# A change to a kernel

A Trainium2 kernel in raw Bass. Each change is traced through the code before it is run; then its result is given, and at the end why.

## The inputs

The reference program's inputs, by name, type and shape:

~~~text
L0_attn_x: float32 [4, 512, 256]
L0_attn_W_K: float32 [16, 128, 256]
L0_attn_W_Q: float32 [16, 128, 256]
L0_attn_W_V: float32 [16, 128, 256]
L0_attn_W_O: float32 [256, 2048]
L0_ffn_weight: float32 [256, 256]
L0_ffn_bias: float32 [256]
L1_attn_in_proj_w: float32 [256, 8512]
L1_attn_conv_w: float32 [4352, 4]
L1_attn_conv_b: float32 [4352]
L1_attn_dt_bias: float32 [64]
L1_attn_A_log: float32 [64]
L1_attn_D_param: float32 [64]
L1_attn_norm_w: float32 [4096]
L1_attn_out_proj_w: float32 [4096, 256]
L1_ffn_gate_w: float32 [704, 256]
L1_ffn_up_w: float32 [704, 256]
L1_ffn_down_w: float32 [256, 704]
L1_ffn_gate_s: float32 [704]
L1_ffn_up_s: float32 [704]
L1_ffn_down_s: float32 [256]
~~~

## The kernel

This version passes the check below. Parts that the changes do not touch are left out, as marked.

~~~python
from contextlib import ExitStack
import concourse.bass as bass
from concourse import mybir
F32 = mybir.dt.float32
BF16 = mybir.dt.bfloat16
F32R = mybir.dt.float32r
ALU = mybir.AluOpType
ACT = mybir.ActivationFunctionType
AX_X = mybir.AxisListType.X
P = 128
EPS = 1e-5
TAPS = 4
def two_layers(nc, x, wqkv, wo_t, w0, b0, w_pair, w_out, w_bc, w_dt, conv_par, dt_bias, a_log,
               d_col, norm_col, gate_t, up_t, down_t, gate_s, up_s, down_s, out):
    NB, S, D = x.shape
    NH = wqkv.shape[0]
    NT = S // P
    KT = D // P
    NPAIR = w_pair.shape[0]
    MH = dt_bias.shape[0]
    HD = P // 2
    F = gate_t.shape[2]
    FT = -(-F // P)
    FR = F - (FT - 1) * P
    SCALE = float(P) ** -0.5
    W = NT * P
    assert FT == 6 and 2 * MH == P and W == 512 and D == 256 and NH % 2 == 0 and NPAIR % 2 == 0 and NT == 4
    P_AT = {3: 0, 2: 512, 0: 896, 1: 1024}
    PT_AT = {0: 0, 1: 512, 3: 896, 2: 1024}
    NP = 1280
    with ExitStack() as ctx:
        def sb(name, shape, dt=F32):
            return ctx.enter_context(nc.sbuf_tensor(name, shape, dt))
        def sem(name):
            return ctx.enter_context(nc.semaphore(name))
        bank = [ctx.enter_context(nc.psum_tensor(f"bank{i}", [P, 512], F32)) for i in range(3)]
        both = ctx.enter_context(nc.psum_tensor("both", [P, 1024], F32))
        bank += [both[:, 0:512], both[:, 512:1024]]
        bank += [ctx.enter_context(nc.psum_tensor(f"bank{i}", [P, 512], F32)) for i in range(5, 8)]
# ... lines 40 to 43 left out
        after = sb("after", [P, P])
# ... lines 45 to 143 left out
        s_q_done = sem("q_done")
        s_v_done = sem("v_done")
        s_k_done = sem("k_done")
        s_q_ev = sem("q_ev")
        s_k_ev = sem("k_ev")
        s_v_ev = sem("v_ev")
# ... lines 150 to 152 left out
        s_exp_done = sem("exp_done")
# ... lines 154 to 158 left out
        s_pt_a = sem("pt_a")
        s_pt_b = sem("pt_b")
        s_pt_c = sem("pt_c")
        s_z_done = sem("z_done")
        s_z_ev = sem("z_ev")
# ... lines 164 to 187 left out
        s_gate_ready = sem("gate_ready")
        s_span = sem("span")
        s_mix_exp = sem("mix_exp")
        s_mix_ready = sem("mix_ready")
# ... lines 192 to 194 left out
        s_xdt_ready = sem("xdt_ready")
        s_xw_ready = sem("xw_ready")
        s_state_done = sem("state_done")
        s_state_ev = sem("state_ev")
# ... lines 199 to 202 left out
        s_hid_ready = sem("hid_ready")
# ... lines 204 to 224 left out
        s_q_hi = sem("q_hi")
# ... lines 226 to 255 left out
        w_fetched, out_fetched = (s_w_fetched0, s_w_fetched1), (s_out_fetched0, s_out_fetched1)
        qkv_split = nc.dram_tensor("qkv_split", [NH, P, 2, 3 * D], F32, kind="Internal").ap()
        pair_split = nc.dram_tensor("pair_split", [NPAIR, P, 2, 2 * D], F32, kind="Internal").ap()
        cum_rows = nc.dram_tensor("cum_rows", [NB, MH, W], F32, kind="Internal").ap()
        out_split = nc.dram_tensor("out_split", [NPAIR, P, D], F32, kind="Internal").ap()
        def first(b):
            return isinstance(b, int) and b == 0
        def head_w(par):
            return w_r[:, par, :, :, :, :].rearrange("p i m k e -> p i (m k e)").bitcast(F32)
        def pair_w(par):
            return w_r[:, par, :, 0:2, :, :].rearrange("p i m k e -> p i (m k e)").bitcast(F32)
        def value_w(par):
            return w_r[:, par, :, 2, :, :].rearrange("p i k e -> p i (k e)").bitcast(F32)
        def head_kept(h):
            return qkv_split[bass.ds(h, 1), :, :, :].rearrange("h p i w -> p (h i) w")
        def pair_kept(n):
            return pair_split[bass.ds(n, 1), :, :, :].rearrange("h p i w -> p (h i) w")
        def out_kept(n):
            return out_split[bass.ds(n, 1), :, :].rearrange("h p w -> p (h w)")
        PE_CREDITS = ((s_z_done, 1), (s_state_done, 1), (s_off_done, 1), (s_projected, 2), (s_ss_done, 1))
        ACT_CREDITS = ((s_exp_done, 1), (s_state_ev, 1), (s_mix_exp, 2))
        DVE_CREDITS = ((s_k_ev, 1), (s_v_ev, 1), (s_pt_a, 1), (s_pt_b, 1), (s_z_ev, 1), (s_x2_done, 1), (s_gate_ready, 1),
# ... lines 278 to 280 left out
        POOL_CREDITS = ((s_squared, 1), (s_w_ready, 2), (s_stored, 32))
        SLOTS = NH + NPAIR
        def v_half(bk):
            return bank[bk][:].rearrange("p (t a e) -> p a t e", t=NT // 2, a=2)
        block = ctx.enter_context(nc.Block())
        FFN_BANKS = ((3, 4), (5, 7))
        N_EARLY, N_LATE = 8, 9
        NCONST = 8
        @block.sync
        def _(sp):
# ... lines 291 to 302 left out
            def x_load(b):
                sp.wait_ge(s_x2_done, b * NT + 1)
                sp.dma_start(x_sb[:], x[bass.ds(b, 1), :, :].rearrange("b (t p) d -> p (b t) d", p=P)).then_inc(s_x_in, 16)
            def head_load(h, par):
                sp.wait_ge(s_w_ready, h + 1)
                sp.dma_start(raw[:, par, :], wqkv[bass.ds(h, 1), :, :].rearrange("h p w -> p (h w)")).then_inc(w_in[par], 16)
            def pair_load(n, par):
                sp.wait_ge(s_w_ready, NH + n + 1)
                sp.dma_start(raw[:, par, 0:2 * D], w_pair[bass.ds(n, 1), :, :].rearrange("h p w -> p (h w)")).then_inc(w_in[par], 16)
            def out_load(n, par):
                sp.wait_ge(s_out_ready, n + 1)
                sp.dma_start(raw_out[:, par, :], w_out[bass.ds(n, 1), :, :].rearrange("h p d -> p (h d)")).then_inc(out_in[par], 16)
            def head_save(h, par):
                sp.wait_ge(s_w_ready, h + 3)
                sp.dma_start(head_kept(h), head_w(par)).then_inc(w_saved[par], 16)
            def pair_save(n, par):
                sp.wait_ge(s_w_ready, NH + n + 3)
                sp.dma_start(pair_kept(n), pair_w(par)).then_inc(w_saved[par], 16)
            def out_save(n, par):
                sp.wait_ge(s_out_ready, n + 3)
                sp.dma_start(out_kept(n), wo_n[:, par, :]).then_inc(out_saved[par], 16)
            def qk_fetch(h, par):
                sp.dma_start(pair_w(par), head_kept(h)[:, :, 0:2 * D]).then_inc(w_fetched[par], 16)
            def v_fetch(h, par):
                sp.dma_start(value_w(par), head_kept(h)[:, :, 2 * D:3 * D]).then_inc(v_fetched[par], 16)
            def pair_fetch(n, par):
                sp.dma_start(pair_w(par), pair_kept(n)).then_inc(w_fetched[par], 16)
            def out_fetch(b, n, par):
                sp.wait_ge(s_projected, b * NPAIR + n + 1)
                sp.dma_start(wo_n[:, par, :], out_kept(n)).then_inc(out_fetched[par], 16)
            def next_heads(b, par):
                sp.wait_ge(s_w_used, b * NPAIR + NPAIR - 1 + par)
                if par == 1:
                    sp.wait_ge(s_xn_lo, (b * 2 + 3) * KT)
                    sp.dma_start(xn_r[:].bitcast(F32), xn_next.bitcast(F32)).then_inc(s_xn_copied, 16)
                qk_fetch(par, par)
                v_fetch(par, par)
            def cum_save(b):
                sp.wait_ge(s_cum_ev, b + 1)
                sp.dma_start(cum_rows[bass.ds(b, 1), :, :].rearrange("b h w -> h (b w)"), neg_cum[0:MH, :]).then_inc(s_cum_saved, 16)
                sp.wait_ge(s_cum_saved, b * 16 + 16)
            def spread_load(b, n, par):
                if isinstance(n, int) and n < 2:
                    sp.wait_ge(s_mix_exp, b * NPAIR + n + 1)
                else:
                    sp.wait_ge(s_grow_ev, b * NPAIR + n - 1)
                sp.dma_start(spread[:, par, :], cum_rows[bass.ds(b, 1), bass.ds(n * 2, 2), :].rearrange("b h w -> b (h w)")
                             .to_broadcast([P, 2 * W])).then_inc(spread_in[par], 16)
            def store(b):
                for half in range(2):
                    sp.wait_ge(s_y_done, b * 2 + half + 3)
                    sp.dma_start(out[bass.ds(b, 1), half * 2 * P:(half + 1) * 2 * P, :].rearrange("b (t p) d -> p (b t) d", p=P),
                                 x2[:, half * 2:half * 2 + 2, :]).then_inc(s_stored, 16)
# ... lines 356 to 431 left out
        def _(pool):
# ... lines 433 to 451 left out
            def rstd_of(g, t0, t1):
                pool.wait_ge(s_ln_var, g + 1)
                pool.tensor_tensor(rstd[:, t0:t1], var_eps[:, t0:t1], minus_half[:, t0:t1], ALU.pow).then_inc(s_ln_rstd, 1)
            def split_low(slot, par, width):
                pool.wait_ge(s_w_hi, slot + 1)
                pool.tensor_tensor(w_r_flat[par][1][:, 0:width], raw[:, par, 0:width],
                                   w_r_flat[par][0][:, 0:width].bitcast(F32), ALU.subtract).then_inc(s_w_ready, 1)
            def weigh_x(b, n, par):
                N = b * NPAIR + n
                pool.wait_ge(s_xdt_ready, N + 2)
                pool.wait_ge(s_state_done, N + 1)
                pool.tensor_tensor(x_w.rearrange("p c (h q) -> p c h q", h=2),
                                   x_dt[:, par, 0:NT - 1, :].rearrange("p c (h q) -> p c h q", h=2),
                                   dec[:, 0:NT - 1, bass.ds(n * 2, 2)].unsqueeze(3).to_broadcast([P, NT - 1, 2, HD]),
                                   ALU.mult).then_inc(s_xw_ready, 1)
            def weigh_c(b, n, par):
                pool.wait_ge(s_grow_ev, b * NPAIR + n + 1)
                pool.tensor_tensor(c_grow[:, par, :, :], c_grow[:, par, :, :],
                                   c_t[:, P:W].unsqueeze(1).to_broadcast([P, 2, W - P]), ALU.mult).then_inc(s_c_grow, 1)
            def carry_states(b, n):
                N = b * NPAIR + n
                pool.wait_ge(s_state_ev, N + 2)
                for c in range(1, NT - 1):
                    if c > 1:
                        pool.wait_ge(s_carried, N * 4 + c * 2 - 2)
                    pool.tensor_tensor(carry[:].rearrange("p (h q) -> p h q", h=2),
                                       state[:, c - 1, :].rearrange("p (h q) -> p h q", h=2),
                                       dec[:, NT - 2 + c, bass.ds(n * 2, 2)].unsqueeze(2).to_broadcast([P, 2, HD]),
                                       ALU.mult).then_inc(s_carried, 1)
                    pool.wait_ge(s_carried, N * 4 + c * 2 - 1)
                    pool.tensor_tensor(state[:, c, :], state[:, c, :], carry[:], ALU.add).then_inc(s_carried, 1)
            def add_squares(b, n):
                N = b * NPAIR + n
                pool.wait_ge(s_squared, N + 2)
                pool.wait_ge(s_summed, N + b + 1)
                pool.tensor_tensor(sumsq[:], sumsq[:], square, ALU.add).then_inc(s_summed, 1)
            def normalised(b, begin=False):
                rstd_of(b * 3, 0, NT)
                if not begin:
                    x_bias(b)
            def x_bias(b):
                pool.wait_ge(s_late, 16 * N_LATE)
                pool.wait_ge(s_ln_xn, b * 3 + 1)
                pool.tensor_tensor(x_sb[:], x_sb[:], b0_bc[:].unsqueeze(1).to_broadcast([P, NT, D]), ALU.add).then_inc(s_x_bias, 1)
            def xn_low(k, dst, d):
                pool.wait_ge(s_xn_hi, k + 1)
                pool.tensor_tensor(dst[:, 1, d, :], xn_t[:, d, :], dst[:, 0, d, :].bitcast(F32), ALU.subtract).then_inc(s_xn_lo, 1)
            def sequence(b, last):
# ... lines 500 to 512 left out
                if not last:
                    normalised(b + 1)
                def pair(n, par, ahead, before=2):
                    if before > 1:
                        add_squares(b, n - 2)
                    weigh_x(b, n, par)
                    if ahead and first(b):
                        split_low(NH + n + 2, par, 2 * D)
                    weigh_c(b, n, par)
                    carry_states(b, n)
                    if not last and before == 1:
                        xn_low(b * 2 + 2, xn_next, 0)
                    if not last and not ahead and par == 0:
                        xn_low(b * 2 + 2, xn_next, 1)
# ... lines 527 to 538 left out
                pool.tensor_tensor(rms[:], ms_eps[:], minus_half[:], ALU.pow).then_inc(s_rms_ready, 1)
            normalised(0, begin=True)
            for h in range(2):
                split_low(h, h, 3 * D)
            x_bias(0)
            sequence(0, False)
            with pool.Fori(1, NB - 1) as b:
                sequence(b, False)
            sequence(NB - 1, True)
        @block.tensor
        def _(pe):
# ... lines 550 to 552 left out
            def mm3(out, w, m, start, stop, **kw):
                for i, (a, b) in enumerate(((0, 1), (1, 0), (0, 0))):
                    ins = mm(out, lhsT=w(a), rhs=m(b), start=(start and i == 0), stop=(stop and i == 2), **kw)
                return ins
            pe.wait_ge(s_consts, NCONST)
            def turn_norm(g, tiles, banks):
                pe.wait_ge(s_ln_xn, g + 1)
                for d in range(KT):
                    for t in tiles:
                        ins = pe.transpose(bank[banks[d]][:, t * P:(t + 1) * P], xn[:, t, d * P:(d + 1) * P], ident[:])
                return ins
            def project(o, par, m, lows=None, src=xn_r):
                for k in range(KT):
                    if lows is not None:
                        pe.wait_ge(s_xn_lo, lows + k + 1)
                    ins = mm3(o, lambda i: w_r[:, par, i, m, k, :], lambda i: src[:, i, k, :], k == 0, k == KT - 1)
                return ins
            def w_wait(b, slot, par):
                if first(b):
                    pe.wait_ge(s_w_ready, slot + 3)
                else:
                    pe.wait_ge(w_fetched[par], ((b - 1) * SLOTS + slot - par + 2) * 8)
            def project_qk(b, h, par, lows=None, src=xn_r):
                N = b * NH + h
                w_wait(b, h, par)
                pe.wait_ge(s_v_ev, N + 1 - par)
                project(bank[0][:], par, 0, lows, src).then_inc(s_q_done, 1)
                pe.wait_ge(s_k_ev, N + 1)
                project(bank[1][:], par, 1, src=src).then_inc(s_k_done, 1)
            def project_v(b, j, par, bk):
                if first(b):
                    pe.wait_ge(s_w_ready, j + 4 - par)
                else:
                    for half in range(2):
                        pe.wait_ge(v_fetched[half], ((b - 1) * NH + j - par + 2) * 8)
                pe.wait_ge(s_q_ev, b * NH + j + 1)
                for x in range(NT // 2):
                    t = par * (NT // 2) + x
                    for k in range(KT):
                        ins = mm3(bank[bk][:, x * D:(x + 1) * D].rearrange("p (a e) -> p a e", a=2),
                                  lambda i: xn_r[:, i, k, t * P:(t + 1) * P], lambda i: w_r[:, :, i, 2, k, :], k == 0, k == KT - 1)
                ins.then_inc(s_v_done, 1)
            def score(b, h, par):
                N = b * NH + h
                pe.wait_ge(s_q_ev, N + 1)
                pe.wait_ge(s_k_ev, N + 2)
                pe.wait_ge(s_exp_done, N + 1)
                for q, bk, at in ((3, 2, 0), (2, 3, 0), (0, 3, 384), (1, 4, 0)):
                    w = (q + 1) * P
                    mm3(bank[bk][:, at:at + w], lambda i: q_r[:, i, q * P:(q + 1) * P], lambda i: k_r[:, i, 0:w], True,
                        True).then_inc(s_scores_done, 1)
            def turn_probs(b, h, par):
                N = b * NH + h
                pe.wait_ge(s_norm_done, N + 1)
                pe.wait_ge(s_y_done, b * 2 + 2)
                pe.wait_ge(s_pt_a, N + 1)
                if par == 0:
                    pe.wait_ge(s_v_ev, N + 2)
                for q in range(NT):
                    ins = pe.transpose(bank[5][:, q * P:(q + 1) * P], prob[:, par, P_AT[q]:P_AT[q] + P], ident[:])
                ins.then_inc(s_turned_a, 1)
                pe.wait_ge(s_pt_b, N + 1)
                for k, q in ((1, 1), (1, 2), (1, 3), (3, 3)):
                    at = PT_AT[k] - PT_AT[1] + (q - k) * P
                    ins = pe.transpose(bank[6][:, at:at + P], prob[:, par, P_AT[q] + k * P:P_AT[q] + (k + 1) * P], ident[:])
                ins.then_inc(s_turned_b, 1)
                pe.wait_ge(s_z_ev, N + 1)
                for q in (2, 3):
                    ins = pe.transpose(bank[7][:, (q - 2) * P:(q - 1) * P], prob[:, par, P_AT[q] + 2 * P:P_AT[q] + 3 * P], ident[:])
                ins.then_inc(s_turned_c, 1)
            def weigh_values(b, h, par):
                N = b * NH + h
                pe.wait_ge(s_pt_a, N + 2)
                pe.wait_ge(s_pt_b, N + 2)
                pe.wait_ge(s_pt_c, N + 1)
                pe.wait_ge(s_v_ev, N + 3 - par)
                for k in range(NT):
                    ins = mm3(bank[7][:, k * P:W], lambda i: v_r[:, par, i, k, :], lambda i: prob_r[:, i, PT_AT[k]:PT_AT[k] + W - k * P],
                              k == 0, True, skip_group_check=True)
                ins.then_inc(s_z_done, 1)
            def out_tile(banks, t):
                return bank[banks[t // 2]][:, (t % 2) * D:(t % 2 + 1) * D]
            def out_heads(t, heads):
                for h in heads:
                    mm(bank[t][:, 0:D], lhsT=z_t[:, h, t * P:(t + 1) * P], rhs=wo_sb[:, h, :], start=(h == 0), stop=False)
            def turn_w0():
                pe.wait_ge(s_setup_dve, 3)
                for o in range(KT):
                    for k in range(KT):
                        ins = pe.transpose(bank[5][:, k * D + o * P:k * D + (o + 1) * P], w0_sb[:, o, k * P:(k + 1) * P], ident[:])
                ins.then_inc(s_setup_pe, 1)
                pe.wait_ge(s_setup_dve, 4)
            def attention_out(b):
                for t, begun in ((2, 0), (0, NH - 2), (1, NH - 2), (3, 0)):
                    out_heads(t, range(begun, NH - 2))
                    pe.wait_ge(s_z_ev, (b + 1) * NH + 1)
                    out_heads(t, range(NH - 2, NH))
                    if first(b) and t == 2:
                        turn_w0()
                    for k in range(KT):
                        ins = mm(bank[t][:, 0:D], lhsT=xn_t[:, k, t * P:(t + 1) * P], rhs=w0_t[:, k, :],
                                 start=False, stop=(k == KT - 1))
                    ins.then_inc(s_attn_out, 1)
            def ffn_hidden(b, f):
                m = P if f < FT - 1 else FR
                pe.wait_ge(s_ffn_hid, b * FT + f + 1)
                for w, bk, done in ((gw_sb, FFN_BANKS[f % 2][0], s_ffn_gate), (uw_sb, FFN_BANKS[f % 2][1], s_ffn_up)):
                    for k in range(KT):
                        ins = mm(bank[bk][0:m, :], lhsT=w[:, k, f * P:f * P + m], rhs=xn_t[:, k, :], start=(k == 0), stop=(k == KT - 1))
                    ins.then_inc(done, 1)
            def ffn_down(b):
                pe.wait_ge(s_ffn_hid, (b + 1) * FT + 2)
                for t in range(NT):
                    for f in range(FT):
                        m = P if f < FT - 1 else FR
                        ins = mm(out_tile(FFN_BANKS[1], t), lhsT=f_hid[0:m, f, t * P:(t + 1) * P], rhs=dw_sb[0:m, f, :],
                                 start=(f == 0), stop=(f == FT - 1))
                ins.then_inc(s_ffn_out, 1)
            def mamba_start(b):
# ... lines 672 to 704 left out
                pe.wait_ge(s_cb_ev, b + 1)
                project_x(b, 0, 0)
                ffn_hidden(b, 3)
                ffn_hidden(b, 4)
                ffn_hidden(b, 5)
                pe.wait_ge(s_b_ev, b + 1)
                project_gate(b, 0, 0)
                pe.wait_ge(s_dec_ready, b + 1)
                pe.wait_ge(s_cum_t_ready, b + 1)
                ffn_down(b)
                project_x(b, 1, 1)
            def project_x(b, n, par):
                N = b * NPAIR + n
                w_wait(b, NH + n, par)
                pe.wait_ge(s_taps_done, N + b * 2 + 2)
                project(bank[1][:], par, 1).then_inc(s_xc_done, 1)
            def project_gate(b, n, par):
                pe.wait_ge(s_gate_ready, b * NPAIR + n + 1)
                pe.wait_ge(s_xdt_half, b * NPAIR + n + 1)
                project(bank[0][:], par, 0).then_inc(s_w_used, 1)
            def turn_x(b, n, par):
                N = b * NPAIR + n
                pe.wait_ge(s_conv_silu, N + b * 2 + 4)
                pe.wait_ge(s_gate_ready, N + 2)
                for bk, t0 in ((0, 0), (2, 2)):
                    for t in (t0, t0 + 1):
                        ins = pe.transpose(bank[bk][:, t * P:(t + 1) * P], xs[:, par, t * P:(t + 1) * P], ident[:])
                    ins.then_inc(s_x_turned, 1)
            def make_states(b, n, par):
                N = b * NPAIR + n
                pe.wait_ge(s_xw_ready, N + 1)
                pe.wait_ge(s_state_ev, N + 1)
                for c in range(NT - 1):
                    ins = mm(bank[2][:, c * P:(c + 1) * P], lhsT=b_sb[:, c, :], rhs=x_w[:, c, :], start=True, stop=True)
                ins.then_inc(s_state_done, 1)
            def off_block(b, n, par):
                N = b * NPAIR + n
                pe.wait_ge(s_carried, (N + 1) * 4)
                pe.wait_ge(s_c_grow, N + 1)
                for c in range(1, NT):
                    for h in range(2):
                        ins = mm(bank[5][h * HD:(h + 1) * HD, c * P:(c + 1) * P], lhsT=state[:, c - 1, h * HD:(h + 1) * HD],
                                 rhs=c_grow[:, par, h, (c - 1) * P:c * P], start=False, stop=True, skip_group_check=True)
                ins.then_inc(s_off_done, 1)
            def in_block(b, n, par):
                N = b * NPAIR + n
                pe.wait_ge(s_mix_ready, N + 2)
                pe.wait_ge(s_xdt_ready, N + 2)
                pe.wait_ge(s_hid_ready, N + 1)
                for c in range(NT):
                    for h in range(2):
                        ins = mm(bank[5][h * HD:(h + 1) * HD, c * P:(c + 1) * P], lhsT=x_dt[:, par, c, h * HD:(h + 1) * HD],
                                 rhs=mix[:, par, h, c * P:(c + 1) * P], start=(c == 0), stop=(c == 0), skip_group_check=True)
            def project_out(b, n, par, begin, last):
                N = b * NPAIR + n
                pe.wait_ge(s_hid_ready, N + 2)
                if first(b):
                    pe.wait_ge(s_out_ready, n + 3)
                else:
                    pe.wait_ge(out_fetched[par], (N - NPAIR - par + 2) * 8)
                for t in range(NT):
                    ins = mm(out_tile((6, 7), t), lhsT=hid[:, t * P:(t + 1) * P], rhs=wo_n[:, par, :],
                             start=begin and t % 2 == 0, stop=last, skip_group_check=True)
                ins.then_inc(s_projected, 1)
            def first_qk(b):
                project_qk(b, 0, 0, lows=b * 2 * KT, src=xn_r if first(b) else xn_next)
            def sequence(b, last):
                def head(h, par, more):
                    if more:
                        project_qk(b, h + 1, 1 - par)
                    turn_probs(b, h, par)
                    if par == 0:
                        project_v(b, h + 1, 1, 0)
                    if more:
                        score(b, h + 1, 1 - par)
                    weigh_values(b, h, par)
                    if more and par == 1:
                        project_v(b, h + 1, 0, 5)
                with pe.Fori(0, NH // 2 - 1) as i:
# ... lines 784 to 786 left out
                pe.wait_ge(s_late, 16 * N_LATE)
                pe.wait_ge(s_v_ev, (b + 1) * NH + 1)
                pe.wait_ge(s_z_ev, (b + 1) * NH - 1)
                out_heads(0, range(NH - 2))
                turn_probs(b, NH - 1, 1)
                pe.wait_ge(s_k_ev, (b + 1) * NH + 1)
                out_heads(1, range(NH - 2))
                weigh_values(b, NH - 1, 1)
# ... lines 795 to 800 left out
                turn_x(b, 0, 0)
                pe.wait_ge(s_res_ready, b + 1)
                if not last:
                    turn_norm(b * 3 + 3, range(NT), (6, 7)).then_inc(s_ln_turned, 1)
                def pair(n, par, more, ahead, before=2):
                    if before > 0:
                        turn_x(b, n, par)
                        off_block(b, n - 1, 1 - par)
                    if not more and not last:
                        pe.wait_ge(s_xdt_half, (b + 1) * NPAIR + 1)
                        pe.wait_ge(s_taps_done, (b + 1) * (NPAIR + 2))
                        first_qk(b + 1)
                    if more:
                        project_gate(b, n + 1, 1 - par)
                    make_states(b, n, par)
                    in_block(b, n, par)
                    if before > 0:
                        project_out(b, n - 1, 1 - par, isinstance(n, int) and n == 1, False)
                    if ahead:
                        project_x(b, n + 2, par)
                pair(0, 0, True, True, before=0)
                if not last:
                    pe.wait_ge(s_ln_xnt, b * 2 + 3)
                    pe.wait_ge(s_xnt_half, b * 2 + 3)
                pair(1, 1, True, True, before=1)
                with pe.Fori(1, NPAIR // 2 - 1) as i:
                    for par in range(2):
                        pair(i * 2 + par, par, True, True)
                pair(NPAIR - 2, 0, True, False)
                pair(NPAIR - 1, 1, False, False)
                if not last:
                    pe.wait_ge(s_xn_copied, (b + 1) * 16)
                    project_v(b + 1, 0, 0, 0)
                off_block(b, NPAIR - 1, 1)
                if not last:
                    pe.wait_ge(s_state_ev, (b + 1) * NPAIR + 1)
                    score(b + 1, 0, 0)
                    pe.wait_ge(s_v_ev, (b + 1) * NH + 2)
                project_out(b, NPAIR - 1, 1, False, True)
                pe.wait_ge(s_summed, (b + 1) * (NPAIR + 1) - (1 if last else 0))
                pe.wait_ge(s_hid_ready, (b + 1) * NPAIR + 1)
                if last:
                    pe.wait_ge(s_squared, (b + 1) * NPAIR + 1)
                for t in range(NT):
                    ins = mm(bank[5][:, t:t + 1], lhsT=sumsq[:, t * P:(t + 1) * P], rhs=ones[:, 0:1], start=True, stop=not last)
                    if last:
                        ins = mm(bank[5][:, t:t + 1], lhsT=square[:, t * P:(t + 1) * P], rhs=ones[:, 0:1], start=False, stop=True)
                ins.then_inc(s_ss_done, 1)
            turn_norm(0, range(NT), (6, 7)).then_inc(s_ln_turned, 1)
            first_qk(0)
            project_v(0, 0, 0, 0)
            score(0, 0, 0)
            pe.wait_ge(s_v_ev, 2)
            sequence(0, False)
            with pe.Fori(1, NB - 1) as b:
                sequence(b, False)
            sequence(NB - 1, True)
        @block.scalar
        def _(act):
            for free, n in ACT_CREDITS:
                act.sem_inc(free, n)
            A = act.activation
            def copy_out(dst, src, done):
                A(dst, src, ACT.Copy).then_inc(done, 1)
            def high_out(dst, src, ready, count, done):
                act.wait_ge(ready, count)
                A(dst, src, ACT.Copy).then_inc(done, 1)
            def qk_high(b, h):
                N = b * NH + h
                act.wait_ge(s_q_done, N + 1)
                A(q_r[:, 0, :], bank[0][:], ACT.Copy, scale=SCALE).then_inc(s_q_hi, 1)
                high_out(k_r[:, 0, :], bank[1][:], s_k_done, N + 1, s_k_hi)
            def v_high(b, j, par, bk):
                high_out(v_r[:, :, 0, par * 2:par * 2 + 2, :], v_half(bk), s_v_done, b * NH + j + 1, s_v_hi)
            def w_high(slot, par, width):
                act.wait_ge(w_in[par], (slot - par + 2) * 8)
                if not isinstance(slot, int) or slot > 1:
                    act.wait_ge(w_saved[par], (slot - par) * 8)
                A(w_r_flat[par][0][:, 0:width], raw[:, par, 0:width], ACT.Copy).then_inc(s_w_hi, 1)
            def exps(b, h, par):
                N = b * NH + h
                for j, (q, bk, at) in enumerate(((3, 2, 0), (2, 3, 0), (0, 3, 384), (1, 4, 0))):
                    w = (q + 1) * P
                    act.wait_ge(s_max_done, N * NT + (j + 1 if bk != 3 else 3))
                    ins = A(prob[:, par, P_AT[q]:P_AT[q] + w], bank[bk][:, at:at + w], ACT.Exp,
                            bias=neg_max[:, par, q:q + 1], accum_out=total[:, par, q:q + 1])
                ins.then_inc(s_exp_done, 1)
            def probs_high(b, h):
                N = b * NH + h
                act.wait_ge(s_z_done, N + 1)
                high_out(prob_r[:, 0, 0:512], bank[5][:], s_turned_a, N + 1, s_pt_a_hi)
                high_out(prob_r[:, 0, 512:1024], bank[6][:], s_turned_b, N + 1, s_pt_b_hi)
                high_out(prob_r[:, 0, 1024:NP], bank[7][:, 0:256], s_turned_c, N + 1, s_pt_c_hi)
            def xn_high(k, dst):
                act.wait_ge(s_ln_xnt, k + 1)
                act.wait_ge(s_xnt_half, k + 1)
                A(dst[:, 0, :, :], xn_t[:], ACT.Copy).then_inc(s_xn_hi, 1)
            def out_high(n, par):
                act.wait_ge(out_in[par], (n - par + 2) * 8)
                act.wait_ge(s_projected, n + 1)
                if not isinstance(n, int) or n > 1:
                    act.wait_ge(out_saved[par], (n - par) * 8)
                A(wo_n[:, par, :], raw_out[:, par, :], ACT.Copy, scale=norm_sb[:, bass.ds(n, 1)]).then_inc(s_out_ready, 1)
            def squares(b, n):
                N = b * NPAIR + n
                act.wait_ge(s_hid_ready, N + 2)
                act.wait_ge(s_summed, N + b + 1)
                A(square, hid, ACT.Square).then_inc(s_squared, 1)
            def gate_tanh(b, n, par):
                N = b * NPAIR + n
                act.wait_ge(s_w_used, b * NPAIR + n + 1)
                act.wait_ge(s_gate_ready, N + 1)
                A(gate_th[:], bank[0][:], ACT.Tanh, scale=0.5).then_inc(s_gate_tanh, 1)
            def tap_now(k, ch, src):
                act.wait_ge(s_conv_silu, k + 1)
                A(conv_acc[:], src, ACT.Identity, bias=conv_sb[:, ch, TAPS:TAPS + 1],
                  scale=conv_sb[:, ch, TAPS - 1:TAPS]).then_inc(s_tap0, 1)
            def conv_tanh(k, over):
                act.wait_ge(s_taps_done, k + 1)
                A(over[:], conv_acc[:], ACT.Tanh).then_inc(s_conv_tanh, 1)
            def pair_conv_start(b, n):
                act.wait_ge(s_xc_done, b * NPAIR + n + 1)
                tap_now(b * (NPAIR + 2) + 2 + n, n if isinstance(n, int) else bass.ds(n, 1), bank[1][:])
            def ffn_tanh(b, f):
                m = P if f < FT - 1 else FR
                act.wait_ge(s_ffn_gate, b * FT + f + 1)
                act.wait_ge(s_ffn_silu, b * FT + f + 1)
                A(f_th[0:m, f % 2, :], bank[FFN_BANKS[f % 2][0]][0:m, :], ACT.Tanh, scale=gs_sb[0:m, f:f + 1]).then_inc(s_ffn_tanh, 1)
            def xn_half(k, bk):
                act.wait_ge(s_ln_turned, k + 1)
                copy_out(xn_t[:, 0, :], bank[bk][:], s_xnt_half)
            def sequence(b, last):
                def head(h, par, more, ahead):
                    if more:
                        qk_high(b, h + 1)
# ... lines 936 to 957 left out
                K = b * (NPAIR + 2)
# ... lines 959 to 986 left out
                def spans(n, par):
                    N = b * NPAIR + n
                    act.wait_ge(spread_in[par], (N - par + 2) * 8)
                    act.wait_ge(s_mix_exp, N + 1)
                    for h in range(2):
                        for c in range(NT):
                            ins = A(span[par][:, h, c * P:(c + 1) * P], spread[:, par, h * W + c * P:h * W + (c + 1) * P], ACT.Relu,
                                    bias=cum_t[:, c, bass.ds(n * 2 + h, 1)])
                    ins.then_inc(s_span, 1)
                def growth(n, par):
                    A(c_grow[:, par, :, :], spread[:, par, :].rearrange("p (h w) -> p h w", h=2)[:, :, P:W], ACT.Exp,
                      scale=-1.0).then_inc(s_grow_ev, 1)
                def mixes(n, par):
                    N = b * NPAIR + n
                    act.wait_ge(s_span, N + 1)
                    act.wait_ge(s_mix_ready, N + 1)
                    A(both[:], span[par].rearrange("p h w -> p (h w)"), ACT.Exp, scale=-1.0).then_inc(s_mix_exp, 1)
                act.wait_ge(s_cum_t_ready, b + 1)
# ... lines 1005 to 1010 left out
                def pair(n, par, more, ahead, begin=False):
                    N = b * NPAIR + n
                    if more:
                        pair_conv_start(b, n + 1)
                    if ahead and first(b):
                        act.wait_ge(s_w_used, N + 1)
                        w_high(NH + n + 2, par, 2 * D)
                    elif not ahead and not last and par == 1:
                        qk_high(b + 1, 0)
                    if more:
                        spans(n + 1, 1 - par)
                        gate_tanh(b, n + 1, 1 - par)
                    act.wait_ge(s_state_done, N + 2)
                    act.wait_ge(s_off_done, N + 1)
                    copy_out(state[:].rearrange("p c q -> p (c q)"), bank[2][:, 0:W - P], s_state_ev)
                    if more:
                        mixes(n + 1, 1 - par)
                        act.wait_ge(s_state_ev, N + 2)
                        conv_tanh(K + n + 3, bank[2])
                        growth(n + 1, 1 - par)
                    if not begin:
                        squares(b, n - 1)
                    if first(b):
                        out_high(n, par)
# ... lines 1035 to 1060 left out
        def _(dve):
# ... lines 1062 to 1066 left out
            def low_of(dst, src, high, ready, count, done):
                dve.wait_ge(ready, count)
                tt(dst, src, high.bitcast(F32), ALU.subtract).then_inc(done, 1)
            def ln_stats(g, src, tiles):
                for t in tiles:
                    ins = dve.bn_stats(stats[:, t, :], src[:, t, :])
                ins.then_inc(s_ln_stats, 1)
                dve.wait_ge(s_ln_stats, g * 2 + 1)
                dve.memset(spacer[:], 0.0)
                for t in tiles:
                    ins = dve.bn_aggr(meanvar[:, t, :], stats[:, t, :])
                ins.then_inc(s_ln_stats, 1)
                dve.wait_ge(s_ln_stats, g * 2 + 2)
                ts(var_eps[:, tiles[0]:tiles[-1] + 1], meanvar[:, tiles[0]:tiles[-1] + 1, 1:2].rearrange("p t o -> p (t o)"),
                   EPS, None, ALU.add).then_inc(s_ln_var, 1)
            def ln_apply(g, src, tiles):
                dve.wait_ge(s_ln_rstd, g + 1)
                for t in tiles:
                    ins = ts(xn[:, t, :], src[:, t, :], meanvar[:, t, 0:1], rstd[:, t:t + 1], ALU.subtract, ALU.mult)
                ins.then_inc(s_ln_xn, 1)
            def ln_out(k, bk):
                dve.wait_ge(s_ln_turned, k + 1)
                dve.tensor_copy(xn_t[:, 1, :], bank[bk][:]).then_inc(s_ln_xnt, 1)
            def qk_low(b, h):
                N = b * NH + h
                dve.wait_ge(s_q_hi, N + 1)
                stt(out=q_r[:, 1, :], in0=bank[0][:], scalar=SCALE, in1=q_r[:, 0, :].bitcast(F32), op0=ALU.mult, op1=ALU.subtract).then_inc(s_q_ev, 1)
                low_of(k_r[:, 1, :], bank[1][:], k_r[:, 0, :], s_k_hi, N + 1, s_k_ev)
            def v_low(b, j, par, bk):
                low_of(v_r[:, :, 1, par * 2:par * 2 + 2, :], v_half(bk), v_r[:, :, 0, par * 2:par * 2 + 2, :],
                       s_v_hi, b * NH + j + 1, s_v_ev)
            def probs_low(b, h):
                N = b * NH + h
                for lo, up, bk, ready, done in ((0, 512, 5, s_pt_a_hi, s_pt_a), (512, 1024, 6, s_pt_b_hi, s_pt_b), (1024, NP, 7, s_pt_c_hi, s_pt_c)):
                    low_of(prob_r[:, 1, lo:up], bank[bk][:, 0:up - lo], prob_r[:, 0, lo:up], ready, N + 1, done)
            def maxima(b, h, par):
                N = b * NH + h
                tiles = ((3, 2, 0), (2, 3, 0), (0, 3, 384), (1, 4, 0))
                def mask(j):
                    q, bk, at = tiles[j]
                    dve.wait_ge(s_scores_done, N * NT + (j + 1 if bk != 3 else 3))
                    diag = bank[bk][:, at + q * P:at + (q + 1) * P]
                    tt(diag, diag, causal_bf[:], ALU.add).then_inc(s_masked, 1)
                def maximum(j):
                    q, bk, at = tiles[j]
                    dve.wait_ge(s_masked, N * NT + j + 1)
                    dve.tensor_reduce(neg_max[:, par, q:q + 1], bank[bk][:, at:at + (q + 1) * P], AX_X, ALU.max,
                                      negate=True).then_inc(s_max_done, 1)
# ... lines 1115 to 1122 left out
            def normalise(b, h, par):
                N = b * NH + h
                dve.wait_ge(s_exp_done, N + 2)
                dve.reciprocal(inv_total[:, par, :], total[:, par, :]).then_inc(s_inv_done, 1)
                dve.wait_ge(s_inv_done, N + 1)
                for q in range(NT):
                    pr = prob[:, par, P_AT[q]:P_AT[q] + (q + 1) * P]
                    ins = ts(pr, pr, inv_total[:, par, q:q + 1], None, ALU.mult)
                ins.then_inc(s_norm_done, 1)
            def pair_gate(b, n, par):
                N = b * NPAIR + n
                dve.wait_ge(s_gate_tanh, N + 1)
                stt(out=gate[:, par, :], in0=gate_th[:], scalar=1.0, in1=bank[0][:], op0=ALU.add, op1=ALU.mult).then_inc(s_gate_ready, 1)
            def conv_tap(k, ch, src, back):
                dve.wait_ge((s_tap0, s_tap1, s_tap2)[back - 1], k + 1)
                stt(out=conv_acc[:, back:W], in0=src[:, 0:W - back], scalar=conv_sb[:, ch, TAPS - 1 - back:TAPS - back],
                    in1=conv_acc[:, back:W], op0=ALU.mult, op1=ALU.add).then_inc((s_tap1, s_tap2, s_taps_done)[back - 1], 1)
            def conv_taps(k, ch, src):
                for back in range(1, TAPS):
                    conv_tap(k, ch, src, back)
            def conv_end(k, dst, over):
                dve.wait_ge(s_conv_tanh, k + 1)
                stt(out=dst, in0=over[:], scalar=1.0, in1=conv_acc[:], op0=ALU.add, op1=ALU.mult).then_inc(s_conv_silu, 1)
            def ffn_hid(b, f):
                m = P if f < FT - 1 else FR
                o, u = FFN_BANKS[f % 2]
                N = b * FT + f
                dve.wait_ge(s_ffn_tanh, N + 1)
                dve.wait_ge(s_ffn_hid, N + 1)
                stt(out=f_silu[0:m, f % 2, :], in0=f_th[0:m, f % 2, :], scalar=1.0, in1=bank[o][0:m, :], op0=ALU.add, op1=ALU.mult).then_inc(s_ffn_silu, 1)
                dve.wait_ge(s_ffn_silu, N + 3)
                dve.wait_ge(s_ffn_up, N + 1)
                stt(out=f_hid[0:m, f, :], in0=bank[u][0:m, :], scalar=us_sb[0:m, f:f + 1], in1=f_silu[0:m, f % 2, :], op0=ALU.mult, op1=ALU.mult).then_inc(s_ffn_hid, 1)
            def wide(t):
                return t[:].rearrange("p t h -> p (t h)")
            def first_layernorm(b):
                dve.wait_ge(s_x_in, (b + 1) * 16)
                ln_stats(b * 3, x_sb, range(NT))
                ln_apply(b * 3, x_sb, range(NT))
# ... lines 1162 to 1183 left out
            def sequence(b, last):
                def head(h, par, more):
                    N = b * NH + h
# ... lines 1187 to 1194 left out
                    dst = z_t[:, h, :] if isinstance(h, int) else z_t[:, bass.ds(h, 1), :].rearrange("p h w -> p (h w)")
                    dve.tensor_copy(dst, bank[7][:]).then_inc(s_z_ev, 1)
                    if more:
                        normalise(b, h + 1, 1 - par)
# ... lines 1199 to 1221 left out
                K = b * (NPAIR + 2)
# ... lines 1223 to 1260 left out
                def tail(n, par):
                    N = b * NPAIR + n
                    def base():
                        dve.wait_ge(s_off_done, N + 2)
                        stt(out=bank[5][:], in0=xs[:, par, :], scalar=d_sb[:, n:n + 1] if isinstance(n, int) else d_sb[:, bass.ds(n, 1)],
                            in1=bank[5][:], op0=ALU.mult, op1=ALU.add).then_inc(s_base_done, 1)
                    def gated():
                        dve.wait_ge(s_base_done, N + 2)
                        dve.wait_ge(s_squared, N + 1)
                        dve.wait_ge(s_projected, N + 2)
                        tt(hid, bank[5][:], gate[:, par, :], ALU.mult).then_inc(s_hid_ready, 1)
                    return base, gated
                def mixed(n, par):
                    dve.wait_ge(s_mix_exp, b * NPAIR + n + 3)
                    tt(mix[:, par, :, :], both[:].rearrange("p (h w) -> p h w", h=2),
                              cb[:].rearrange("p t i -> p (t i)").unsqueeze(1).to_broadcast([P, 2, W]), ALU.mult).then_inc(s_mix_ready, 1)
                def pair(n, par, more, begin=False):
                    N = b * NPAIR + n
                    ch = n + 1 if isinstance(n, int) else bass.ds(n + 1, 1)
                    if not begin:
                        weighted(n, par)
                        base, gated = tail(n - 1, 1 - par)
                        base()
                        gated()
                    if more:
                        conv_taps(K + n + 3, ch, bank[1])
                        if not begin:
                            dve.wait_ge(s_hid_ready, N + 1)
                        pair_gate(b, n + 1, 1 - par)
                        conv_end(K + n + 3, xs[:, 1 - par, :], bank[2])
                        mixed(n + 1, 1 - par)
                    elif not last:
                        qk_low(b + 1, 0)
                def weighted(n, par):
                    N = b * NPAIR + n
                    for half, (bk, t0) in enumerate(((0, 0), (2, 2))):
                        dve.wait_ge(s_x_turned, N * 2 + half + 1)
                        tt(x_dt[:, par, t0:t0 + 2, :].rearrange("p t (h q) -> p t h q", h=2),
                           bank[bk][:].rearrange("p (t h q) -> p t h q", t=NT, h=2)[:, t0:t0 + 2, :, :],
                           dt_sb[:, t0:t0 + 2, bass.ds(n * 2, 2)].unsqueeze(3).to_broadcast([P, 2, 2, HD]),
                           ALU.mult).then_inc((s_xdt_half, s_xdt_ready)[half], 1)
                weighted(0, 0)
                mixed(0, 0)
# ... lines 1304 to 1343 left out
def kernel(**inputs):
# ... lines 1345 to 1348 left out
    def tiles(w_t):
        return w_t.reshape(-1, P, w_t.shape[1]).transpose(1, 0, 2)
    NH, DH, D = a["L0_attn_W_Q"].shape
# ... lines 1352 to 1356 left out
    both = np.stack([w_in[:, 0:inner], w_in[:, inner:2 * inner]])
    both = both.reshape(2, D // P, P, pairs, P).transpose(3, 2, 0, 1, 4)
    conv = np.concatenate([a["L1_attn_conv_w"], a["L1_attn_conv_b"][:, None]], axis=1)
    F = a["L1_ffn_gate_w"].shape[0]
    ft = -(-F // P)
    def column(v):
        c = np.zeros((ft * P,), v.dtype)
        c[:F] = v
        return c.reshape(ft, P).T
# ... lines 1366 to 1390 left out
    for name, v in arrays.items():
        v = np.ascontiguousarray(v)
        fed[f"in_{name}"] = v
        aps[name] = nc.dram_tensor(f"in_{name}", v.shape, mybir.dt.from_np(v.dtype), kind="ExternalInput").ap()
    aps["out"] = nc.dram_tensor("out_0", arrays["x"].shape, F32, kind="ExternalOutput").ap()
# ... lines 1396 to 1398 left out
~~~

## The check

Each version is built for the chip and then run in the instruction-level simulator with its race detector on. The run must end, and the outputs must be finite and agree with the reference within bounds. A version can fail by a data race, a semaphore race, a deadlock, NaN or inf, wrong values, a read of memory that it has not written, or a refusal by the build. The simulator fills memory that was never written with NaN and refuses most reads of bytes that still belong to an earlier tile.

## Change 1, to the kernel above

~~~diff
--- before.py
+++ after.py
@@ -576,8 +576,8 @@
                 N = b * NH + h
                 w_wait(b, h, par)
                 pe.wait_ge(s_v_ev, N + 1 - par)
+                pe.wait_ge(s_k_ev, N + 1)
                 project(bank[0][:], par, 0, lows, src).then_inc(s_q_done, 1)
-                pe.wait_ge(s_k_ev, N + 1)
                 project(bank[1][:], par, 1, src=src).then_inc(s_k_done, 1)
             def project_v(b, j, par, bk):
                 if first(b):
@@ -585,18 +585,19 @@
                 else:
                     for half in range(2):
                         pe.wait_ge(v_fetched[half], ((b - 1) * NH + j - par + 2) * 8)
-                pe.wait_ge(s_q_ev, b * NH + j + 1)
+                if par == 1:
+                    pe.wait_ge(s_q_ev, b * NH + j + 1)
                 for x in range(NT // 2):
                     t = par * (NT // 2) + x
                     for k in range(KT):
                         ins = mm3(bank[bk][:, x * D:(x + 1) * D].rearrange("p (a e) -> p a e", a=2),
                                   lambda i: xn_r[:, i, k, t * P:(t + 1) * P], lambda i: w_r[:, :, i, 2, k, :], k == 0, k == KT - 1)
                 ins.then_inc(s_v_done, 1)
-            def score(b, h, par):
+            def score(b, h, par, begin=False):
                 N = b * NH + h
-                pe.wait_ge(s_q_ev, N + 1)
                 pe.wait_ge(s_k_ev, N + 2)
-                pe.wait_ge(s_exp_done, N + 1)
+                if begin:
+                    pe.wait_ge(s_exp_done, N + 1)
                 for q, bk, at in ((3, 2, 0), (2, 3, 0), (0, 3, 384), (1, 4, 0)):
                     w = (q + 1) * P
                     mm3(bank[bk][:, at:at + w], lambda i: q_r[:, i, q * P:(q + 1) * P], lambda i: k_r[:, i, 0:w], True,
@@ -605,27 +606,24 @@
                 N = b * NH + h
                 pe.wait_ge(s_norm_done, N + 1)
                 pe.wait_ge(s_y_done, b * 2 + 2)
-                pe.wait_ge(s_pt_a, N + 1)
                 if par == 0:
                     pe.wait_ge(s_v_ev, N + 2)
                 for q in range(NT):
                     ins = pe.transpose(bank[5][:, q * P:(q + 1) * P], prob[:, par, P_AT[q]:P_AT[q] + P], ident[:])
                 ins.then_inc(s_turned_a, 1)
-                pe.wait_ge(s_pt_b, N + 1)
                 for k, q in ((1, 1), (1, 2), (1, 3), (3, 3)):
                     at = PT_AT[k] - PT_AT[1] + (q - k) * P
                     ins = pe.transpose(bank[6][:, at:at + P], prob[:, par, P_AT[q] + k * P:P_AT[q] + (k + 1) * P], ident[:])
                 ins.then_inc(s_turned_b, 1)
-                pe.wait_ge(s_z_ev, N + 1)
                 for q in (2, 3):
                     ins = pe.transpose(bank[7][:, (q - 2) * P:(q - 1) * P], prob[:, par, P_AT[q] + 2 * P:P_AT[q] + 3 * P], ident[:])
                 ins.then_inc(s_turned_c, 1)
             def weigh_values(b, h, par):
                 N = b * NH + h
-                pe.wait_ge(s_pt_a, N + 2)
-                pe.wait_ge(s_pt_b, N + 2)
-                pe.wait_ge(s_pt_c, N + 1)
-                pe.wait_ge(s_v_ev, N + 3 - par)
+                if par == 0:
+                    pe.wait_ge(s_v_ev, N + 3)
+                else:
+                    pe.wait_ge(s_pt_c, N + 1)
                 for k in range(NT):
                     ins = mm3(bank[7][:, k * P:W], lambda i: v_r[:, par, i, k, :], lambda i: prob_r[:, i, PT_AT[k]:PT_AT[k] + W - k * P],
                               k == 0, True, skip_group_check=True)
@@ -713,13 +711,15 @@
                 pe.wait_ge(s_cum_t_ready, b + 1)
                 ffn_down(b)
                 project_x(b, 1, 1)
-            def project_x(b, n, par):
+            def project_x(b, n, par, waited=False):
                 N = b * NPAIR + n
-                w_wait(b, NH + n, par)
+                if not waited:
+                    w_wait(b, NH + n, par)
                 pe.wait_ge(s_taps_done, N + b * 2 + 2)
                 project(bank[1][:], par, 1).then_inc(s_xc_done, 1)
             def project_gate(b, n, par):
-                pe.wait_ge(s_gate_ready, b * NPAIR + n + 1)
+                if isinstance(n, int) and n == 0:
+                    pe.wait_ge(s_gate_ready, b * NPAIR + n + 1)
                 pe.wait_ge(s_xdt_half, b * NPAIR + n + 1)
                 project(bank[0][:], par, 0).then_inc(s_w_used, 1)
             def turn_x(b, n, par):
@@ -733,14 +733,15 @@
             def make_states(b, n, par):
                 N = b * NPAIR + n
                 pe.wait_ge(s_xw_ready, N + 1)
-                pe.wait_ge(s_state_ev, N + 1)
                 for c in range(NT - 1):
                     ins = mm(bank[2][:, c * P:(c + 1) * P], lhsT=b_sb[:, c, :], rhs=x_w[:, c, :], start=True, stop=True)
                 ins.then_inc(s_state_done, 1)
-            def off_block(b, n, par):
+            def off_wait(b, n):
                 N = b * NPAIR + n
                 pe.wait_ge(s_carried, (N + 1) * 4)
                 pe.wait_ge(s_c_grow, N + 1)
+            def off_block(b, n, par):
+                N = b * NPAIR + n
                 for c in range(1, NT):
                     for h in range(2):
                         ins = mm(bank[5][h * HD:(h + 1) * HD, c * P:(c + 1) * P], lhsT=state[:, c - 1, h * HD:(h + 1) * HD],
@@ -748,20 +749,19 @@
                 ins.then_inc(s_off_done, 1)
             def in_block(b, n, par):
                 N = b * NPAIR + n
-                pe.wait_ge(s_mix_ready, N + 2)
-                pe.wait_ge(s_xdt_ready, N + 2)
+                if isinstance(n, int) and n == 0:
+                    pe.wait_ge(s_mix_ready, N + 2)
                 pe.wait_ge(s_hid_ready, N + 1)
                 for c in range(NT):
                     for h in range(2):
                         ins = mm(bank[5][h * HD:(h + 1) * HD, c * P:(c + 1) * P], lhsT=x_dt[:, par, c, h * HD:(h + 1) * HD],
                                  rhs=mix[:, par, h, c * P:(c + 1) * P], start=(c == 0), stop=(c == 0), skip_group_check=True)
-            def project_out(b, n, par, begin, last):
-                N = b * NPAIR + n
-                pe.wait_ge(s_hid_ready, N + 2)
+            def out_wait(b, n, par):
                 if first(b):
                     pe.wait_ge(s_out_ready, n + 3)
                 else:
-                    pe.wait_ge(out_fetched[par], (N - NPAIR - par + 2) * 8)
+                    pe.wait_ge(out_fetched[par], (b * NPAIR + n - NPAIR - par + 2) * 8)
+            def project_out(b, n, par, begin, last):
                 for t in range(NT):
                     ins = mm(out_tile((6, 7), t), lhsT=hid[:, t * P:(t + 1) * P], rhs=wo_n[:, par, :],
                              start=begin and t % 2 == 0, stop=last, skip_group_check=True)
@@ -804,6 +804,8 @@
                     turn_norm(b * 3 + 3, range(NT), (6, 7)).then_inc(s_ln_turned, 1)
                 def pair(n, par, more, ahead, before=2):
                     if before > 0:
+                        off_wait(b, n - 1)
+                        out_wait(b, n - 1, 1 - par)
                         turn_x(b, n, par)
                         off_block(b, n - 1, 1 - par)
                     if not more and not last:
@@ -813,11 +815,13 @@
                     if more:
                         project_gate(b, n + 1, 1 - par)
                     make_states(b, n, par)
+                    if ahead:
+                        w_wait(b, NH + n + 2, par)
                     in_block(b, n, par)
                     if before > 0:
                         project_out(b, n - 1, 1 - par, isinstance(n, int) and n == 1, False)
                     if ahead:
-                        project_x(b, n + 2, par)
+                        project_x(b, n + 2, par, waited=True)
                 pair(0, 0, True, True, before=0)
                 if not last:
                     pe.wait_ge(s_ln_xnt, b * 2 + 3)
@@ -831,14 +835,16 @@
                 if not last:
                     pe.wait_ge(s_xn_copied, (b + 1) * 16)
                     project_v(b + 1, 0, 0, 0)
+                off_wait(b, NPAIR - 1)
                 off_block(b, NPAIR - 1, 1)
                 if not last:
                     pe.wait_ge(s_state_ev, (b + 1) * NPAIR + 1)
-                    score(b + 1, 0, 0)
+                    score(b + 1, 0, 0, begin=True)
                     pe.wait_ge(s_v_ev, (b + 1) * NH + 2)
+                out_wait(b, NPAIR - 1, 1)
+                pe.wait_ge(s_hid_ready, (b + 1) * NPAIR + 1)
                 project_out(b, NPAIR - 1, 1, False, True)
                 pe.wait_ge(s_summed, (b + 1) * (NPAIR + 1) - (1 if last else 0))
-                pe.wait_ge(s_hid_ready, (b + 1) * NPAIR + 1)
                 if last:
                     pe.wait_ge(s_squared, (b + 1) * NPAIR + 1)
                 for t in range(NT):
~~~

### Trace

1. The diff, in order.
- `project_qk`: the `s_k_ev >= N + 1` wait moves ahead of the bank 0 projection. Banks 0 and 1.
- `project_v`: `s_q_ev >= b * NH + j + 1` is kept only under `par == 1`. Its target is `bank[bk]`.
- `score`: the `s_q_ev` wait goes, and the `s_exp_done` wait stays only with `begin=True`. Banks 2, 3, 4.
- `turn_probs`: the `s_pt_a`, `s_pt_b` and `s_z_ev` waits go. Banks 5, 6, 7.
- `weigh_values`: `s_v_ev` for par 0, `s_pt_c` for par 1. Bank 7, `prob_r`, `v_r`.
- `project_x`: a `waited` flag. `project_gate`: the `s_gate_ready` wait only for n == 0. Banks 1, 0.
- `make_states`: the `s_state_ev` wait goes. Bank 2.
- `off_block` and `project_out`: waits split into `off_wait` and `out_wait`. Banks 5, 6, 7, `hid`, `wo_n`.
- `in_block`: `s_mix_ready` only for n == 0, and `s_xdt_ready` goes.
- `pair` and the tail of `sequence`: the split waits are placed, and `s_hid_ready` moves ahead of the last `project_out`.

2. `project_qk`: can the earlier `s_k_ev` wait block? `s_k_ev` starts at 1 by credit. For N = 0 it wants 1, which is met. For N = 1 it wants 2, which `score(0, 0, 0)` already waited for as `N + 2`. For N = 5 it wants 6, and `score` of head 4 waited for 6. The move costs nothing in order or progress.

3. `project_v`: which calls have par 0, and which bank does each write? The printed calls are `project_v(b, h + 1, 1, 0)` (par 1, bank 0), `project_v(b, h + 1, 0, 5)` (par 0, bank 5), and `project_v(0, 0, 0, 0)` and `project_v(b + 1, 0, 0, 0)` (par 0, bank 0). So two calls with par 0 write bank 0, which is also the q bank.

4. First trip, by hand. The tensor queue runs `first_qk(0)`, then `project_v(0, 0, 0, 0)`.
- `project_qk(0, 0, 0, ...)`: w_wait wants `s_w_ready >= 3`; `s_v_ev >= 1` and `s_k_ev >= 1` are met by credit. It writes bank 0, `s_q_done` = 1, then bank 1, `s_k_done` = 1.
- Readers of bank 0: the scalar engine in `qk_high`, `A(q_r[:, 0, :], bank[0][:], ...)` after `s_q_done >= 1`; then the vector engine in `qk_low`, `stt(out=q_r[:, 1, :], in0=bank[0][:], ...)` after `s_q_hi >= 1`, which raises `s_q_ev`.
- `project_v`: `first(b)` holds, so `s_w_ready >= 0 + 4 - 0 = 4`. The old `s_q_ev >= 1` is skipped since par is 0. Then `mm3(bank[0][:, ...])` starts.

5. Does `s_w_ready >= 4` stand in for `s_q_ev >= 1`? Its credit is 2, so 4 means two `split_low` calls. Pool runs `split_low(0, 0, ...)` and `split_low(1, 1, ...)`, each waiting only for `s_w_hi`. `s_w_hi` comes from `w_high`, which for slots 0 and 1 waits only on `w_in`. The scalar engine's start order is left out. Even if it placed `w_high` of slot 1 after `qk_high`, that would cover only the scalar read. The vector read in `qk_low` is a later event on another engine, and nothing in this chain waits for it.

6. Do other waits between the q projection and the v projection help? Inside `project_qk` the k projection passes `src=src` without `lows`, so it has no waits. The `s_k_ev` wait, formerly between the two projections, wants only the credit and now stands before both. The later `score(0, 0, 0)` waits `s_k_ev >= 2`, which implies the q eviction, but it is issued after the v writes. So the tensor engine writes bank 0, all partitions, columns 0 to 511, with no order against the two reads of q. The Trainium skill's "PSUM — Partial Sum Buffer" page says two engines on the same bank and quadrant at once are a collision that hardware does not arbitrate, and that it can give readers wrong data.

7. Batch boundary: `project_v(b + 1, 0, 0, 0)` follows `pe.wait_ge(s_xn_copied, (b + 1) * 16)`. That copy waits for `s_w_used` and `s_xn_lo`, and `v_fetched` follows from the same queue. `qk_low(b + 1, 0)` runs at the end of the vector engine's last pair, and none of those semaphores depends on it. Calls between them, such as `in_block`, want `s_hid_ready >= N + 1`, which precedes it. The same hole stands at each boundary.

8. The par 0 calls into bank 5 inside `head` do not use bank 0, and `score(b, h + 1, ...)` before them has waited for `s_k_ev`. That raise follows the q eviction on the same in-order vector queue. So those calls do not need the dropped wait.

9. `score` without `s_q_ev`: `qk_low` issues q before k on a strict FIFO queue, so `s_k_ev >= N + 2` covers q. Without `s_exp_done`: score of head 3 needs exps of head 2; `turn_probs` of head 2 waits for `s_norm_done`, raised by `normalise`, which waited `s_exp_done >= N + 2`. Whether `s_norm_done` has a credit falls in left-out credit lines, but reading a normalised `prob` already requires none.

10. `turn_probs` and `weigh_values`: the order of `probs_low`, `v_low` and the z copy in the vector `head` is left out, so whether `s_v_ev >= N + 3` covers the three probability evictions at par 0 cannot be settled here.

11. Mamba side.
- `project_gate(n + 1)` for n = 0: `turn_x(b, 0, 0)` waited `s_gate_ready >= N + 2`, the same count.
- `make_states` at N = 5: `off_wait(n - 1)` wants `s_carried >= 20`, and `carry_states` of pair 4 waited `s_state_ev >= 6`, the dropped count.
- `in_block`: `s_xw_ready >= N + 1` follows `weigh_x`, which waited `s_xdt_ready >= N + 2`; for n >= 1 that raise comes after `mixed(n)` on the vector queue, and for n == 0 the `s_mix_ready` wait is kept.
- `project_out(n - 1)` needs `s_hid_ready >= N + 1`, which `in_block` waits for just before.

12. Can the earlier waits block? `out_wait(n - 1)` in batch 0 wants `s_out_ready >= n + 2`, raised by `out_high(n - 1)`, which needs `s_projected >= n`: the credit of 2 plus projections through pair n - 3 suffice. `w_wait(NH + n + 2)` sits after `make_states`; `w_high` needs `s_w_used >= N + 1` from an earlier pair, and `split_low` follows `weigh_x`, whose inputs are already issued. No cycle appears.

13. Weighing. The bank 0 overwrite is met first, at the very first v projection, and it has no ordering edge on any schedule. Stale or mixed q values could follow, but a race detector should report the unordered access before any comparison of outputs. Step 10 stays unsettled and comes later. The forecast is a data race on bank 0 between the v projection and the eviction of q.

Verdict before the run: it fails with a data race (chance of passing: 3 in 100).

### Result

The version failed with a data race.

~~~text
PsumBankConflict: PSUM bank conflict (core 0): Activation READ(bank0) and the earlier PE WRITE(bank0) both use PSUM bank 0, partitions 0-31, and nothing orders them: the earlier instruction is PE instruction #32 and engine Activation is only synchronized with PE instructions through #14.
Prior Instruction I-1372 :  PE Matmult out=[dt.float32@bank0_set+256:[[512, 128], [1, 256]]] in=[dt.float32r@w_r_set+640:[[3072, 128], [1536, 2], [1, 128]], dt.float32r@xn_r_set+640:[[2048, 128], [1, 128]]] start_tensor_calc=False stop_tensor_calc=True tile_size=(128, 128) tile_position=(0, 0)  update:S[v_done]++1
Current Instruction I-4102 : ACT Activation wait:S[q_done]>=1 out=[dt.float32r@place_r_set:[[6656, 128], [1, 512]]] in=[dt.float32@bank0_set:[[512, 128], [1, 512]], 0, 0.08838834764831845, 0] func=ActivationFunctionType.Copy  update:S[q_hi]++1
~~~

## Trying a fix

Steps 4 to 6 found this. PE instruction #32 writes bank0+256, the `x == 1` half of v, with `v_done`; Activation's q read, behind `q_done >= 1`, knows PE only through #14. The wait must follow `bk == 0`, also covering step 7's boundary.

~~~diff
--- before.py
+++ after.py
@@ -586,5 +586,5 @@
                     for half in range(2):
                         pe.wait_ge(v_fetched[half], ((b - 1) * NH + j - par + 2) * 8)
-                if par == 1:
+                if bk == 0:
                     pe.wait_ge(s_q_ev, b * NH + j + 1)
                 for x in range(NT // 2):
~~~

Every v projection into bank 0 again follows both q reads, since `s_q_ev` is raised after `s_q_hi`. These waits stood in the passing kernel, so no deadlock should come. Bank 5 calls stay covered by `score`'s `s_k_ev` wait. The remaining risk is the unprinted order in the vector `head`: `s_v_ev >= N + 3` likely covers the probability evictions only if `probs_low` runs before `v_low`. The other dropped waits recount as implied. Chance of passing: 87 in 100.

The patched version passed the check.

The run confirms that the wait under `bk == 0` closes the race; the patched version was not run on a chip. The patch cures the fault. Among the printed calls it takes back the removal of the `s_q_ev` wait only for the two par 0 calls into bank 0; the par 0 call into bank 5 still goes without it. The one edit restores both waits together, so no run tested the batch boundary alone. The printed code shows no other place to mend.

## Why change 1 failed

The deciding rule comes from the message and from the Trainium skill's "PSUM — Partial Sum Buffer" page: two engines on one bank and quadrant must be ordered. Before the change, the unconditional `s_q_ev` wait in `project_v` gave that order, since the semaphore is raised after both reads of q. On a chip (not run), the v matmuls could collide with the copy or overwrite q before it is read, so the fault is not one of the simulator alone.

The trace in hindsight. The forecast was right, and steps 3 to 6 decided it. Step 5 was sure only of the vector read, since the scalar start order is left out; the message shows the scalar read is unordered as well. Step 7's batch boundary has the same hole, but no run names it, and the repair covers it. Step 10 rested on left-out lines; the patched version also leaves those waits out and passes, which settles them for the simulator, along with the removals in steps 9 and 11 and the moved waits in step 12.

To carry over. When a wait in a shared helper is made conditional, list every call with its real bank argument and check that the condition holds wherever the wait is still needed and no other wait implies it (here, wherever bank 0 is overwritten), including start-up and batch-boundary calls.
